# A change to a kernel

A Trainium2 kernel in raw Bass. Each change is traced through the code before it is run; then its result is given, and at the end why.

## The inputs

From the reference program:

~~~python
kernel_name = 'mk_prb_d1_jaxref_r8_32df17'
~~~

The reference program's inputs, by name, type and shape:

~~~text
L0_attn_x: float32 [8, 1024, 128]
L0_attn_W_off: float32 [128, 64]
L0_attn_b_off: float32 [64]
L0_attn_W_attn: float32 [128, 32]
L0_attn_b_attn: float32 [32]
L0_attn_W_out: float32 [128, 128]
L0_attn_b_out: float32 [128]
L0_ffn_router_w: float32 [8, 128]
L0_ffn_expert_bias: float32 [8]
L0_ffn_w1: float32 [8, 256, 128]
L0_ffn_w3: float32 [8, 256, 128]
L0_ffn_w2: float32 [8, 128, 256]
L0_ffn_sw1: float32 [2, 256, 128]
L0_ffn_sw3: float32 [2, 256, 128]
L0_ffn_sw2: float32 [2, 128, 256]
~~~

## The kernel

This version passes the check below. Parts that the changes do not touch are left out, as marked.

~~~python
from contextlib import ExitStack
import numpy as np
import concourse.bass as bass
from concourse import mybir
ALU = mybir.AluOpType
ACT = mybir.ActivationFunctionType
AX = mybir.AxisListType
F32 = mybir.dt.float32
F16 = mybir.dt.float16
I32 = mybir.dt.int32
I16 = mybir.dt.int16
U32 = mybir.dt.uint32
P = 128
BATCH, SEQ = 8, 1024
TOK = BATCH * SEQ
NT = TOK // P
BLK = 512
TPB = BLK // P
NB = TOK // BLK
TPS = SEQ // P
HEADS, POINTS = 8, 4
HP = HEADS * POINTS
E, NSH, HID = 8, 2, 256
NE = E + NSH
CHOICES = 2
PROJ = 2 * HP + E
# ... lines 27 to 29 left out
PAIRS = [(u, v) for u, lo, hi in RUNS for v in range(lo, hi)]
NPAIR = len(PAIRS)
# ... lines 32 to 49 left out
XS = 4096.0
WS = 64.0
EPS = 1e-5
LO16, HI16 = 16, 8
GRP = 8
NG = HP // GRP
W1, W3, W2 = 0, HID, 2 * HID
WCOL = 3 * HID
UNITS = TOK // BLK * NSH * 2
ROUND = 8
# ... lines 60 to 63 left out
SENT = NB // 2
LOW_BY_DVE = 4
HIGH_AT, LOW_AT = (5, 8), (8, 10)
DVE_TILES = 11
CSUM_BLOCK = 8
# ... lines 69 to 82 stand in the diff
FIRST_SORT = AW_TILES[0]
SECOND_SORT = [t for t in AW_TILES[1] if t not in FIRST_SORT]
SORT_ORDER = FIRST_SORT + SECOND_SORT + [t for t in range(NT) if t not in FIRST_SORT + SECOND_SORT]
# ... lines 86 to 107 left out
    job.place = q
# ... lines 109 to 114 left out
def constants():
# ... lines 116 to 124 left out
    away = np.zeros((P, NPAIR), np.float32)
# ... lines 126 to 182 left out
def layer_kernel(nc, x, wall, wproj, bproj, w_out, b_out, const, out, sorted_rows, y_rows):
    with ExitStack() as ctx:
        def sb(name, shape, dt):
            return ctx.enter_context(nc.sbuf_tensor(name, shape, dt))
        def sem(name):
            return ctx.enter_context(nc.semaphore(name))
        pAB = ctx.enter_context(nc.psum_tensor("pAB", [P, 4, 512], F32))
        pA, pB = pAB[:, 0:2, :], pAB[:, 2:4, :]
        pY = ctx.enter_context(nc.psum_tensor("pY", [P, 2, 512], F32))
        pV = ctx.enter_context(nc.psum_tensor("pV", [P, 2, 512], F32))
        base = sb("base", [P, NT, P], F32)
        rows = sb("rows", [P, NT, ROWW], I32)
        xT = sb("xT", [P, NB, TPB, 2, P], F16)
        wsp = sb("wsp", [P, 2, NE, WCOL], F16)
        whi, wlo = wsp[:, 0], wsp[:, 1]
        wraw = sb("wraw", [P, 2, W2], F32)
        proj = sb("proj", [P, NT, PROJ], F32)
        wp_raw = sb("wp_raw", [P, PROJ], F32)
        wp = sb("wp", [P, 2, PROJ], F16)
        bp = sb("bp", [P, PROJ], F32)
# ... lines 203 to 211 stand in the diff
        hotT = units[:, 2:6, :].bitcast(F16)
        hbuf = sb("hbuf", [P, 4, 512], F32)
        second = wsp[:, :, :, W2:WCOL].bitcast(F32)
# ... lines 215 to 217 left out
        for name, a in const.items():
            c[name] = sb("c_" + name, list(a.shape), a.dtype)
        hot = sb("hot", [P, 2, TPS, NG, LO16, GRP], F16)
        hot_row = hot[:].rearrange("p s t g b h -> p (s t g b h)")
        early = hot_row.bitcast(F32)
        stage = hot_row[:, 4 * TPB * 2 * P:].rearrange("p (r j s c) -> p r j s c", r=4, j=TPB, s=2)
        stats = early[:, 0:6 * NT].rearrange("p (t k) -> p t k", k=6)
        st = early[:, 6 * NT:14 * NT].rearrange("p (k t) -> p k t", t=NT)
        rt = early[:, 14 * NT:26 * NT].rearrange("p (k t) -> p k t", t=NT)
# ... lines 227 to 232 left out
        paired = free_lo[:, 256:1152].bitcast(F16).rearrange("p (g t) -> p g t", g=NPAIR)
        scan = free_lo[:, 1152:2944].rearrange("p (g t) -> p g t", g=NPAIR)
        place = free_hi[:, 0:NPAIR * NT].rearrange("p (g t) -> p g t", g=NPAIR)
        seg = sb("seg", [P, 3, NPAIR], F32)
        seg16 = sb("seg16", [P, 2, NPAIR], F16)
        segi = sb("segi", [P, 3, NPAIR], I32)
        seg_keep = sb("seg_keep", [P, 2, NPAIR], F32)
# ... lines 240 to 250 left out
        count = aw_row[:, 15 * P:16 * P]
# ... lines 252 to 278 left out
        yt = xT[:].rearrange("p i j s c -> p (i j s c)").bitcast(F32).rearrange("p (t c) -> p t c", c=P)
# ... lines 280 to 283 left out
        extra_w = early[:, 1728:1728 + NPAIR]
        tsel = small[:].rearrange("p r c -> p (r c)").bitcast(F16).rearrange("p (g c) -> p g c", g=BATCH * 2)
        rows16 = rows[:].bitcast(F16)
        rows32 = rows[:].bitcast(F32)
        meta32 = meta.bitcast(F32)
        xe16 = xe.bitcast(F16)
        xe32 = xe.bitcast(F32)
        pV16 = pV[:].bitcast(F16)
        pC16 = pY[:].bitcast(F16)[:, 1, :].rearrange("p (s c) -> p s c", s=2)
# ... lines 293 to 295 left out
        first_in = sem("first_in")
        const_in = sem("const_in")
        w_split_hi = sem("w_split_hi")
# ... lines 299 to 305 stand in the diff
        dv = sem("dv")
        var_ready = sem("var_ready")
        root_ready = sem("root_ready")
# ... lines 309 to 328 left out
        seg_done = sem("seg_done")
        count_ready = sem("count_ready")
        seg_kept = sem("seg_kept")
        extras_ready = sem("extras_ready")
        spread_ready = sem("spread_ready")
        sides_done = sem("sides_done")
# ... lines 335 to 341 stand in the diff
        offset_added = sem("offset_added")
        place_ready = sem("place_ready")
        place_done = sem("place_done")
        slot_ready = sem("slot_ready")
        ident_ready = sem("ident_ready")
        tab_ready = sem("tab_ready")
        tab_done = sem("tab_done")
# ... lines 349 to 384 left out
        n_const = len(const) + 1
# ... lines 386 to 392 left out
        def halves(i):
            if i % 2:
                return rows16[:, TPB * i:TPB * (i + 1), 0:2 * P].rearrange("p j (s c) -> p j s c", s=2)
# ... lines 396 to 402 left out
        def _(sp):
            for q in range(NQ):
                sp.dma_start(base_blk[:, NB // NQ * q:NB // NQ * (q + 1), :],
                             x_blk[NB // NQ * q:NB // NQ * (q + 1)].rearrange("i p w -> p i w")).then_inc(x_in[q], 16)
# ... lines 407 to 413 stand in the diff
            for k in range(SENT):
                sp.wait_ge(rows_lo, 2 * k + 1)
                sp.dma_start(xT[:, 2 * k].rearrange("p j s c -> p (j s) c"), stage[:, k % 4].rearrange("p j s c -> p (j s c)"),
                             transpose=True).then_inc(xt_in[k % 4], 16)
                sp.dma_start(rows[:, 2 * TPB * k:2 * TPB * k + TPB, 0:CW], stage[:, k % 4].rearrange("p j s c -> p j (s c)").bitcast(I32)
# ... lines 419 to 424 left out
            for m in range(APAIRS):
# ... lines 426 to 432 left out
                if m % 4 == 1:
# ... lines 434 to 436 left out
                    sp.dma_start(second[:, :, e, :], wall[e, :, W2:WCOL].rearrange("p (h c) -> p h c", h=2)).then_inc(w2_ready, 16)
# ... lines 438 to 444 left out
            def load_extra(a, landed):
                with sp.register(f"extra{a}") as tile:
                    sp.reg_load(tile, segi[0:1, 1, a:a + 1])
                    at = nc.s_assert_within(sp.snap(tile), 0, TILES - 1, skip_runtime_bounds_check_because="clamped")
                    sp.dma_start(xe[:, a - 1], sorted_tiles[bass.ds(at, 1)].rearrange("o p w -> p (o w)")).then_inc(landed, 16)
            sp.wait_ge(first_sorted, 16 * len(FIRST_SORT))
            sp.wait_ge(second_sorted, 16 * len(SECOND_SORT))
            sp.wait_ge(sorted_in, 16 * (NT - AW_ROWS))
# ... lines 453 to 469 left out
            sp.wait_ge(out_done, 16 * NB)
# ... lines 471 to 473 left out
        def _(pe):
            def turn(g, r):
# ... lines 476 to 484 left out
                for s in range(2):
                    for j in range(TPB):
                        mm = pe.transpose(pC16[:, s, j * P:(j + 1) * P], rows16[:, TPB * i + j, s * P:(s + 1) * P], c["ident"][:])
                mm.then_inc(turned, 1)
            def project(g, r):
# ... lines 490 to 498 left out
                if i == CSUM_BLOCK:
                    pe.wait_ge(const_in, 16 * n_const)
                    pe.matmul(pV[:, r % 2, 3 * P:4 * P], c["ones32"][:], wo[:], start=True, stop=True).then_inc(csum_done, 1)
                for j in range(TPB):
                    for m, (s, w) in enumerate(((0, 0), (0, 1), (1, 0), (1, 1))):
                        mm = pe.matmul(pV[:, r % 2, j * PROJ:(j + 1) * PROJ],
                                       xT[:, i, j, s, :],
                                       wp[:, w, :], start=(m == 0), stop=(m == 3))
                mm.then_inc(proj_done, 1)
            def routing_products(g, u):
                n = ROUND * g + u
                if n == SEG_UNIT:
                    pe.wait_ge(seg_ready, 1)
# ... lines 512 to 532 stand in the diff
                    pe.wait_ge(tsel_ready, 1)
                    pe.wait_ge(first_done, 2)
                    pe.wait_ge(seg_kept, 1)
                    for k in range(2):
                        mm = pe.matmul(pV[:, k, :], c["low_sel"][:],
                                       tsel[:, 8 * k:8 * k + 8, :].rearrange("p b c -> p (b c)"), start=True, stop=True)
                    mm.then_inc(table_done, 1)
            def first_products(b, u):
# ... lines 541 to 543 left out
                xi = lambda s: xT[:, bass.ds(2 * b + u // 4, 1), :, s, :].rearrange("p o j c -> p (o j) c")
                for bank, col in ((pA, W1), (pB, W3)):
                    w = slice(col + h * P, col + (h + 1) * P)
                    out4 = bank[:, u % 2, :].rearrange("p (j c) -> p j c", j=TPB)
                    pe.matmul(out4, whi[:, x, w], xi(0), start=True, stop=False)
                    pe.matmul(out4, whi[:, x, w], xi(1), start=False, stop=False)
                    mm = pe.matmul(out4, wlo[:, x, w], xi(0), start=False, stop=True)
                mm.then_inc(l1, 1)
            def second_products(b, u):
                n, i, x, h = 8 * b + u, 2 * b + u // 4, (u // 2) % 2, u % 2
# ... lines 554 to 565 stand in the diff
                m = ROUND * (g - ATT) + u
                pe.wait_ge(hot_turned[u % TURNS], 16 * (2 * (g - ATT) + u // TURNS + 1))
                if past(m, 2):
                    pe.wait_ge(v_read, m - 1)
                for k in range(2 * NG):
                    for s in range(2):
                        mm = pe.matmul(pV[:, u % 2, k * 64:(k + 1) * 64], hotT[:, u % TURNS, k * P:(k + 1) * P],
                                       table[:, bass.ds(2 * (g - ATT) + u // 4, 1), s, :].rearrange("p o c -> p (o c)"),
                                       start=(s == 0), stop=(s == 1))
                mm.then_inc(v_done, 1)
            def early_units(g, r):
                e = EARLY_AT.get(4 * g + r)
                if e is None:
                    return
                pe.wait_ge(w_split, e // 2 % 2 + 1)
# ... lines 581 to 595 stand in the diff
            straight(EARLY, ROUND * ATT, routing)
            pe.wait_ge(table_ready, 1)
            straight(ROUND * ATT, ROUND * (ATT + 1), both)
            rounds(pe, ATT + 1, UNITS // ROUND - 1, both)
# ... lines 600 to 644 left out
            def spread_sides():
                pe.wait_ge(spread_ready, 1)
                pe.wait_ge(v_read, APAIRS)
                for b in range(2):
                    mm = pe.matmul(pV[:, b, :], c["ones"][:], spread.rearrange("p t m -> p (t m)")[:, b * BLK:(b + 1) * BLK],
                                   start=True, stop=True)
                mm.then_inc(sides_done, 1)
            def r_turn(g, r):
# ... lines 653 to 660 left out
                for k in range(job.experts):
                    for s in range(2):
                        mm = pe.transpose(pT16[:, job.i % 2, k, s, :], xe16[:, 2 * job.i + k, s * P:(s + 1) * P], c["ident"][:])
                mm.then_inc(d_turn, 1)
            def r_first(g, r):
# ... lines 666 to 675 left out
                else:
                    pe.wait_ge(hf_done, UNITS)
                for bank, col, done in ((2 * (q % 2), W1, d_a), (2 * (q % 2) + 1, W3, d_l1)):
                    for k in range(job.experts):
                        x = lambda s: xrT[:, job.step, s, job.t % 2, :] if job.main else xeT[:, job.i % RING, k, s, :]
                        for h in range(2):
# ... lines 682 to 689 left out
                            mm = pe.matmul(o, lo, x(0), start=False, stop=True)
                            if job.main:
                                ready_first(job.t + 1, k, col + h * P)
                    mm.then_inc(done, 1)
                if q == 1:
                    spread_sides()
            def r_second(g, r):
# ... lines 697 to 703 left out
                else:
                    pe.wait_ge(y_read, NB)
                for k in range(job.experts):
                    o = pY[:, q % 2, k * P:(k + 1) * P]
                    for h in range(2):
# ... lines 709 to 713 left out
                        mm = pe.matmul(o, hbuf[:, q % 4, c0:c0 + P], w, start=(h == 0), stop=(h == 1))
# ... lines 715 to 718 left out
                mm.then_inc(d_l2, 1)
# ... lines 720 to 722 left out
        def _(act):
            for dst, src in [(wp_raw[:], wproj), (c["ident"][:], const["ident"]), (bp[:], bproj)]:
                act.dma_start(dst, src).then_inc(first_in, 16)
            def split_high(g, r):
                act.wait_ge(w_in[r], 16 * (g + 1))
                nc.scalar.activation(whi[:, bass.ds(2 * g + r, 1), 0:W2].rearrange("p o c -> p (o c)"),
                                     wraw[:, r, 0:W2], ACT.Copy, scale=WS).then_inc(w_split_hi, 1)
# ... lines 730 to 735 left out
            nc.scalar.activation(wp[:, 0, :], wp_raw[:], ACT.Copy, scale=WS).then_inc(wp_hi, 1)
            def normalise(g, r):
# ... lines 738 to 741 left out
                for j in range(TPB if i < DVE_TILES else TPB - 1):
                    t = TPB * i + j
                    a = nc.scalar.activation(xs[:, r, j, :], base[:, t, :], ACT.Identity, bias=st[:, 1, t:t + 1],
                                             scale=st[:, 7, t:t + 1])
                a.then_inc(xs_ready, 1)
            def turned_copy(g, r):
# ... lines 748 to 752 left out
                for s in range(2 if k < LOW_BY_DVE else 1):
                    a = nc.scalar.copy(xT[:, i, :, s, :], pC16[:, s, :].rearrange("p (j c) -> p j c", j=TPB))
                a.then_inc(xt_ready, 1)
            def later_roots(g, r):
                for k, step in ROOT_AT.items():
                    if 4 * g + r == step:
# ... lines 759 to 767 stand in the diff
                n = 8 * b + u
                act.wait_ge(l1, n + 1)
                if past(n, 2):
                    act.wait_ge(hf_done, n - 1)
                nc.scalar.activation((early_silu if is_early(n) else silu)[:, u % 2, :], pA[:, u % 2, :], ACT.Silu,
                                     scale=1 / (XS * WS)).then_inc(silu_done, 1)
            def early_units(g, r):
                e = EARLY_AT.get(4 * g + r)
                if e is not None:
                    silu_unit(0, e)
            pipeline(act, NB, 4, 4, [(0, normalise), (0, shared_high), (2, turned_copy), (0, later_roots), (4, early_units)])
            def exponentials(g, u):
# ... lines 780 to 789 stand in the diff
                if n == LOGIT_UNIT:
                    act.wait_ge(logit_ready, 1)
                    nc.scalar.activation(weight, weight, ACT.Exp).then_inc(logit_exp, 1)
                if n == ROWS_UNIT:
                    nc.scalar.copy(ident32[:], c["ident"][:]).then_inc(ident_ready, 1)
                    for r in range(4):
                        act.wait_ge(xt_in[r], 16 * (SENT // 4))
                    act.wait_ge(xt_ready, NB - SENT)
                    act.wait_ge(xt_low, NB - SENT - LOW_BY_DVE)
                    nc.scalar.copy(first_x[:].rearrange("p (b s) -> p b s", s=2), xT[:, 0:NB:2, 0, :, 0]).then_inc(first_done, 1)
                    act.wait_ge(first_done, 1)
                    for k in range(2 * BATCH):
                        a = nc.scalar.activation(tsel[:, k, :], c["high_mask"][:], ACT.Copy, scale=first_x[:, k:k + 1])
                    a.then_inc(first_done, 1)
# ... lines 804 to 811 stand in the diff
                    act.wait_ge(place_done, 1)
                    nc.scalar.activation(size, offsets, ACT.Abs).then_inc(size_ready, 1)
                if n == WHOLE_UNIT:
                    act.wait_ge(size_ready, 1)
                    nc.scalar.copy(whole, size).then_inc(size_ready, 1)
                if n == SIGN_UNIT:
                    nc.scalar.activation(signs, offsets, ACT.Sign).then_inc(size_ready, 1)
            def sums(g, u):
                m = ROUND * (g - ATT) + u
                act.wait_ge(v_read, m + 1)
                if past(m, 2):
                    act.wait_ge(attn_saved, m - 1)
                for t in range(2):
# ... lines 825 to 841 stand in the diff
            straight(ROUND * ATT, ROUND * (ATT + 1), both)
            rounds(act, ATT + 1, UNITS // ROUND, both)
            straight(UNITS, UNITS + 3, both)
            def r_xt(g, r):
# ... lines 846 to 851 left out
                if job.i >= RING:
                    act.wait_ge(d_l1, [j.place for j in JOBS if j.i == job.i - RING][0] + 1)
                nc.scalar.copy(xeT[:, job.i % RING, 0:job.experts], pT16[:, job.i % 2, 0:job.experts]).then_inc(d_xt, 1)
            def r_silu(g, r):
# ... lines 856 to 860 left out
                else:
                    act.wait_ge(hf_done, UNITS)
                    act.wait_ge(l2, UNITS)
                nc.scalar.activation(silu[:, q % 2, 0:job.cols], pAB[:, 2 * (q % 2), 0:job.cols], ACT.Silu,
                                     scale=1 / (XS * WS)).then_inc(d_silu, 1)
                if q == 1:
                    act.wait_ge(sides_done, 1)
                    nc.scalar.copy(sides.rearrange("p t k e -> p (t k e)"), pV[:].rearrange("p b c -> p (b c)")).then_inc(sides_ready, 1)
# ... lines 869 to 875 stand in the diff
                pool.sem_inc(pool_go, 1)
                low, high = (halves(i)[:, :, s, :] for s in (1, 0))
                nc.gpsimd.tensor_tensor(low, xs[:, r, :, :], high, ALU.subtract).then_inc(rows_lo, 1)
            pipeline(pool, NB, 4, 4, [(0, rows_low)])
            pool.wait_ge(const_in, 16 * n_const)
            nc.gpsimd.tensor_copy(rows[:, :, DEST], c["dest"][:]).then_inc(meta_init, 1)
            pool.wait_ge(cw_pair, 1)
            for m, (choice, k) in enumerate(((5, 8), (4, 9))):
                nc.gpsimd.tensor_tensor(r8[:, choice], r8[:, choice], rt[:, k, :].unsqueeze(2).broadcast_to([P, NT, E]),
                                        ALU.mult).then_inc(cw_part, 1)
# ... lines 886 to 892 left out
            for n, t in enumerate(SORT_ORDER):
                if n < AW_ROWS:
                    pool.wait_ge(hf_done, PACE_FROM + n * (AW_UNIT - PACE_FROM) // AW_ROWS)
                else:
                    pool.wait_ge(hf_done, AW_UNIT + (n - AW_ROWS) * (PACE_FROM + PACE - AW_UNIT) // (NT - AW_ROWS))
# ... lines 898 to 900 left out
            def r_send(job):
                t = job.t
                pool.wait_ge(d_y, max(job.place, LAST_EXTRA) + 1)
# ... lines 904 to 909 left out
            pool.wait_ge(out_done, 16 * NB)
# ... lines 911 to 914 left out
        def _(dve):
            v = nc.vector
            steps = [0]
            def then(ins):
                steps[0] += 1
                ins.then_inc(dv, 1)
                dve.wait_ge(dv, steps[0])
            def split_low(g, r):
                row = lambda a: a[:, bass.ds(2 * g + r, 1), 0:W2].rearrange("p o c -> p (o c)")
                dve.wait_ge(w_split_hi, 2 * g + r + 1)
                v.scalar_tensor_tensor(row(wlo), wraw[:, r, 0:W2], WS, row(whi), ALU.mult, ALU.subtract).then_inc(w_split, 1)
            def block_statistics(i):
                if i % (NB // NQ) == 0:
                    dve.wait_ge(x_in[i // (NB // NQ)], 16)
                for t in range(TPB * i, TPB * (i + 1)):
                    ins = v.bn_stats(stats[:, t, :], base[:, t, :])
                ins.then_inc(stats_done, 1)
            def variances(k):
# ... lines 933 to 940 left out
                v.tensor_scalar(st[:, 4, part], st[:, 2, part], 1.0 / P / (2 * XS) ** 2, EPS / (2 * XS) ** 2,
                                ALU.mult, ALU.add).then_inc(var_ready, 1)
            def scales(part):
# ... lines 944 to 949 left out
                v.scalar_tensor_tensor(row(1), row(0), -0.5, row(7), ALU.mult, ALU.mult).then_inc(scaled, 1)
# ... lines 951 to 955 left out
            dve.wait_ge(wp_hi, 1)
            v.scalar_tensor_tensor(wp[:, 1, :], wp_raw[:], WS, wp[:, 0, :], ALU.mult, ALU.subtract).then_inc(small_split, 1)
# ... lines 958 to 960 left out
            def later_parts(g, r):
# ... lines 962 to 969 left out
                    block_statistics(later)
                if i == 4:
# ... lines 972 to 980 stand in the diff
                    t = TPB * i + TPB - 1
                    dve.wait_ge(scaled, PART_OF[i] + 1)
                    dve.wait_ge(rows_lo, i - 3)
                    then(v.tensor_scalar(xs[:, r, TPB - 1, :], base[:, t, :], st[:, 7, t:t + 1], st[:, 1, t:t + 1], ALU.mult, ALU.add))
# ... lines 985 to 989 left out
            def read_projections(g, r):
                i = 4 * g + r
                dve.wait_ge(proj_done, i + 1)
                if i == CSUM_BLOCK:
                    dve.wait_ge(csum_done, 1)
                    v.tensor_scalar(csum[:], pV[:, CSUM_BLOCK % 2, 3 * P:4 * P], 1 / XS, None, ALU.mult)
                v.scalar_tensor_tensor(proj[:, bass.ds(TPB * i, TPB), :],
                                       pV[:, r % 2, 0:TPB * PROJ].rearrange("p (j c) -> p j c", c=PROJ), 1 / (XS * WS),
                                       bp[:].unsqueeze(1).broadcast_to([P, TPB, PROJ]),
                                       ALU.mult, ALU.add).then_inc(proj_read, 1)
# ... lines 1000 to 1003 left out
            def turned_low(g, r):
                i = 4 * g + r
                k = i // 2
                if i % 2 and k >= LOW_BY_DVE:
                    dve.wait_ge(turned, k + 1)
                    dve.wait_ge(xt_ready, k + 1)
                    v.tensor_copy(xT[:, i, :, 1, :], pC16[:, 1, :].rearrange("p (j c) -> p j c", j=TPB)).then_inc(xt_low, 1)
            def hf_unit(b, u):
# ... lines 1012 to 1015 left out
                v.scalar_tensor_tensor(hbuf[:, u % 4, :], pB[:, u % 2, :], 1 / (XS * WS),
                                       (early_silu if is_early(n) else silu)[:, u % 2, :], ALU.mult, ALU.mult).then_inc(hf_done, 1)
# ... lines 1018 to 1023 left out
            def add_shared(b, u):
# ... lines 1025 to 1029 left out
                v.scalar_tensor_tensor(row, pY[:, u // 4, :], 1.0, row, ALU.mult, ALU.add).then_inc(y_read, 1)
            shared_parts = [(0, hf_unit, 0, UNITS), (4, add_shared, 0, UNITS)]
            unit = [EARLY]
            def shared_unit():
                straight(unit[0], unit[0] + 1, shared_parts)
                unit[0] += 1
            dve.wait_ge(proj_read, NB)
# ... lines 1037 to 1050 left out
            v.tensor_tensor(rt[:, 4, :], rt[:, 2, :], rt[:, 0, :], ALU.subtract).then_inc(gap_ready, 1)
# ... lines 1052 to 1056 left out
            shared_unit()
            first_pair = 0
            for u, lo, hi in RUNS:
                n = hi - lo
                ins = v.tensor_tensor(paired[:, first_pair:first_pair + n], member[:, lo:hi],
                                      member[:, u:u + 1].broadcast_to([P, n, NT]), ALU.mult)
                first_pair += n
            then(ins)
            shared_unit()
            flat = paired.rearrange("p g t -> p (g t)")
            v.memset(seg16[:, 0, 0:1], 0.0)
            then(v.tensor_tensor_scan(scan.rearrange("p g t -> p (g t)"), flat, flat, 0.0, ALU.add, ALU.max))
# ... lines 1069 to 1078 stand in the diff
                dve.wait_ge(row_in[r], 16 * (SENT // 4))
                dve.wait_ge(xt_in[r], 16 * (SENT // 4))
            then(v.tensor_tensor(halves4, weight4[:, :, :, 0:2], weight4[:, :, :, 2:4], ALU.max))
            then(v.tensor_tensor(wmax[:, 0], halves4[:, :, :, 0], halves4[:, :, :, 1], ALU.max))
# ... lines 1083 to 1088 stand in the diff
            then(v.tensor_reduce(tab_f[:], tab_scr, AX.X, ALU.add))
            v.tensor_copy(tab16[:], tab_f[:, 0:2]).then_inc(tab_ready, 1)
            shared_unit()
            v.tensor_tensor(weight4, weight4, wide4(wmax[:, 0]), ALU.subtract).then_inc(logit_ready, 1)
            shared_unit()
            fl = [a.rearrange("p (t k) -> p t k", k=HP) for a in fl16]
            idx3 = idx.rearrange("p (t k) -> p t k", k=HP)
            for r in range(4):
# ... lines 1097 to 1107 stand in the diff
                then(v.tensor_copy(words[:, 2 + h, :], part(0, h)))
            for h in range(2):
                then(v.tensor_tensor(words[:, h, :], words[:, h, :], words[:, 2 + h, :], ALU.bitwise_or))
            then(v.tensor_scalar(words[:, 1, :], words[:, 1, :], 2 * HALF * FIELD, None, ALU.logical_shift_left))
            then(v.tensor_tensor(words[:, 0, :], words[:, 0, :], words[:, 1, :], ALU.bitwise_or))
            v.memset(seg[:, 2, 1:2], 0.0).then_inc(tsel_ready, 1)
            shared_unit()
            assert unit[0] >= LOGIT_UNIT
# ... lines 1116 to 1118 left out
            assert unit[0] >= PLACE_UNIT
            dve.wait_ge(place_done, 1)
            v.tensor_copy(slot[:], pV[:, 1, 256:256 + NT]).then_inc(slot_ready, 1)
# ... lines 1122 to 1138 left out
            for k in range(2):
                ins = v.tensor_tensor(table[:, 4 * k:4 * k + 4].rearrange("p b s c -> p (b s) c"),
                                      pV[:, k, :].rearrange("p (g c) -> p g c", g=8), same, ALU.mult)
            ins.then_inc(table_ready, 1)
# ... lines 1143 to 1156 left out
            v.memset(seg[:, 0, 0:1], 0.0).then_inc(scratch_free, 1)
            shared_unit()
            def one_hot(g, u):
# ... lines 1160 to 1163 left out
                src = proj_i16[:, bass.ds(TPS * batch, TPS), 0:HP].rearrange("p t (g h) -> p t g h", h=GRP)
                for k in range(LO16 // 4 * (u % 4), LO16 // 4 * (u % 4 + 1)):
                    ins = v.tensor_scalar(hot[:, (u // 4 + 1) % 2, :, :, k, :], src, float(k), None, ALU.is_equal)
                if u % 4 == 3:
                    ins.then_inc(hot_ready, 1)
            def weighted_high(g, u):
# ... lines 1170 to 1178 left out
                src = proj_i16[:, tiles, HP:2 * HP].rearrange("p t (g h) -> p t g h", h=GRP)
                w = proj[:, tiles, HP:2 * HP].rearrange("p t (g h) -> p t g h", h=GRP)
                for k in range(HI16 // 4 * quarter, HI16 // 4 * (quarter + 1)):
                    ins = v.scalar_tensor_tensor(aw[:, (u + 2) // 4 % 2, :, :, k, :], src, float(k), w, ALU.is_equal, ALU.mult)
                if quarter == 3:
                    ins.then_inc(aw_ready, 1)
            def weigh(g, u):
# ... lines 1186 to 1188 left out
                if u % 4 == 0:
                    dve.wait_ge(aw_ready, 2 * (g - ATT) + (u // 4 + 1))
                dve.wait_ge(v_done, m + 1)
                v.tensor_tensor(parts[:, u % 2].rearrange("p t c -> p (t c)"), pV[:, u % 2, :],
                                aw[:, u // 4, 2 * (u % 4):2 * (u % 4) + 2].rearrange("p t g a h -> p (t g a h)"),
                                ALU.mult).then_inc(v_read, 1)
# ... lines 1195 to 1205 left out
            def extra_table():
                f = lambda k: seg[:, k, :]
                dve.wait_ge(seg_kept, 1)
# ... lines 1209 to 1214 left out
                v.scalar_tensor_tensor(active[:], f(0), 0.0, f(1), ALU.is_gt, ALU.mult).then_inc(extras_ready, 1)
            def spread_out(g, u):
                if ROUND * g + u == SPREAD_UNIT:
                    for r in range(TURNS):
                        dve.wait_ge(hot_turned[r], 16 * (BATCH - 1))
                    v.tensor_tensor(spread, c["ident"][:, 0:TILES].unsqueeze(2).broadcast_to([P, TILES, 2 * E]),
                                    tab_f[:, 2:2 + 2 * E].unsqueeze(1).broadcast_to([P, TILES, 2 * E]),
                                    ALU.mult).then_inc(spread_ready, 1)
            start, end = ROUND * ATT, UNITS
            both = shared_parts[:1] + [(0, one_hot, start + 4, end - 4), (2, weigh, start, end),
# ... lines 1225 to 1240 left out
            def r_hf(g, r):
# ... lines 1242 to 1247 left out
                v.scalar_tensor_tensor(hbuf[:, q % 4, 0:job.cols], pAB[:, 2 * (q % 2) + 1, 0:job.cols], 1 / (XS * WS), silu[:, q % 2, 0:job.cols],
                                       ALU.mult, ALU.mult).then_inc(d_hf, 1)
                if q == 1:
                    extra_table()
            def side_products(g, r):
                job = JOBS[UNROLL * g + r]
                if job.main and job.turns:
# ... lines 1255 to 1259 left out
                    v.tensor_tensor(side_scr[:, job.step % 2], meta32[:, 2 * job.step:2 * job.step + 2, 0:E].unsqueeze(2).broadcast_to([P, 2, 2, E]),
                                    sides[:, 2 * job.step:2 * job.step + 2], ALU.mult).then_inc(side_parts, 1)
# ... lines 1262 to 1266 left out
            def extra_shares(g, r):
# ... lines 1268 to 1271 left out
                for k in range(job.experts):
                    a = 2 * job.i + k + 1
                    v.tensor_tensor(extra_w[:, a:a + 1], xe32[:, a - 1, CW + COMER[a]:CW + COMER[a] + 1], active[:, a:a + 1],
                                    ALU.mult).then_inc(extra_parts, 1)
            def y_first(g, r):
                job = JOBS[UNROLL * g + r]
# ... lines 1278 to 1284 stand in the diff
                        dve.wait_ge(d_y, q)
                    v.scalar_tensor_tensor(yt[:, job.t], pY[:, q % 2, 0:P], share_w[:, job.t, 0:1], yt[:, job.t],
                                           ALU.mult, ALU.add).then_inc(y_half, 1)
                else:
# ... lines 1289 to 1291 left out
                    row = yt[:, bass.ds(extra_tile[a], 1)].rearrange("p o c -> p (o c)")
                    v.scalar_tensor_tensor(row, pY[:, q % 2, 0:P], extra_w[:, a:a + 1], row, ALU.mult, ALU.add
                                           ).then_inc(y_half if job.experts == 2 else d_y, 1)
            def y_second(g, r):
                job = JOBS[UNROLL * g + r]
                q = job.place
# ... lines 1298 to 1300 left out
                if job.main:
                    v.scalar_tensor_tensor(yt[:, job.t], pY[:, q % 2, P:2 * P], share_w[:, job.t, 1:2], yt[:, job.t],
                                           ALU.mult, ALU.add).then_inc(d_y, 1)
# ... lines 1304 to 1311 left out
            def r_attention(g, r):
                q = UNROLL * g + r
                for tile in range(ADDS * q, min(ADDS * (q + 1), NT)):
                    ins = add_attention(tile)
                    if tile % TPB == TPB - 1:
                        ins.then_inc(attn_added, 1)
            dve.wait_ge(y_read, NB)
# ... lines 1319 to 1321 left out
def kernel(**inputs):
# ... lines 1323 to 1332 left out
    const = constants()
# ... lines 1334 to 1350 left out
~~~

## The check

Each version is built for the chip and then run in the instruction-level simulator with its race detector on. The run must end, and the outputs must be finite and agree with the reference within bounds. A version can fail by a data race, a semaphore race, a deadlock, NaN or inf, wrong values, a read of memory that it has not written, or a refusal by the build. The simulator fills memory that was never written with NaN and refuses most reads of bytes that still belong to an earlier tile.

## Change 1, to the kernel above

~~~diff
--- before.py
+++ after.py
@@ -69,14 +69,15 @@
 ATT = 4
 APAIRS = NT // 2
 TURNS = 4
-EARLY = 5
-EARLY_AT = {6 + 2 * e: e for e in range(EARLY)}
-ROWS_UNIT = 9
-GAP_UNIT, SEG_UNIT, TAB_UNIT, PLACE_UNIT, TABLE_UNIT = 8, 12, 13, 16, 17
+EARLY = 4
+EARLY_AT = {6: 0, 8: 1, 10: 2, 11: 3}
+ROWS_UNIT = 8
+GAP_UNIT, SEG_UNIT, TAB_UNIT, PLACE_UNIT, TABLE_UNIT = 7, 11, 13, 16, 17
+RANK_UNIT = 12
 OFFSET_UNIT, LOGIT_UNIT, ABS_UNIT, WHOLE_UNIT, SIGN_UNIT = 12, 15, 16, 17, 18
 SPREAD_UNIT = UNITS - 4
 REG_LOAD = 4
-PACE_FROM, PACE = 14, 45
+PACE_FROM, PACE = 13, 46
 AW_WORDS = 2 * TPS * HI16 * HP
 AW_AT = NT * P // 2
 AW_TILES = [list(range((AW_AT + AW_WORDS // 2 * k) // ROWW, -(-(AW_AT + AW_WORDS // 2 * (k + 1)) // ROWW))) for k in range(2)]
@@ -203,9 +204,7 @@
         wo = sb("wo", [P, P], F32)
         csum = sb("csum", [P, P], F32)
         ident32 = sb("ident32", [P, P], F32)
-        bo_raw = sb("bo_raw", [P, P], F32)
-        bo = sb("bo", [P, P], F16)
-        share = sb("share", [P, P], F16)
+        bo = sb("bo", [P, P], F32)
         units = sb("units", [P, 6, 512], F32)
         silu = units[:, 0:2, :]
         xs = units[:, 0:4, :].rearrange("p r (j c) -> p r j c", j=TPB)
@@ -299,7 +298,6 @@
         w_split = sem("w_split")
         w2_ready = sem("w2_ready")
         wp_hi = sem("wp_hi")
-        share_set = sem("share_set")
         small_split = sem("small_split")
         pool_go = sem("pool_go")
         stats_done = sem("stats_done")
@@ -335,7 +333,7 @@
         sides_ready = sem("sides_ready")
         side_parts = sem("side_parts")
         share_ready = sem("share_ready")
-        y_cleared = sem("y_cleared")
+        y_biased = sem("y_biased")
         y_half = sem("y_half")
         extra_parts = sem("extra_parts")
         offset_ready = sem("offset_ready")
@@ -407,7 +405,7 @@
                 if q == NQ // 2 - 1:
                     for r in range(2):
                         sp.dma_start(wraw[:, r, 0:W2], wall[r, :, 0:W2]).then_inc(w_in[r], 16)
-            for dst, src in [(wo[:], w_out), (bo_raw[:], b_out.broadcast_to([P, P]))] + [(c[k][:], const[k]) for k in const if k != "ident"]:
+            for dst, src in [(wo[:], w_out), (bo[:], b_out.broadcast_to([P, P]))] + [(c[k][:], const[k]) for k in const if k != "ident"]:
                 sp.dma_start(dst, src).then_inc(const_in, 16)
             for r in range(2):
                 sp.dma_start(second[:, :, r, :], wall[r, :, W2:WCOL].rearrange("p (h c) -> p h c", h=2)).then_inc(w2_ready, 16)
@@ -512,21 +510,25 @@
                     pe.matmul(pV[:, 0, 0:NPAIR], c["before"][:], seg16[:, 1, :], start=True, stop=False)
                     pe.matmul(pV[:, 0, 0:NPAIR], c["ones"][:], seg16[:, 0, :], start=False, stop=True)
                     pe.matmul(pV[:, 0, 32:32 + NPAIR], c["ones"][:], seg16[:, 0, :], start=True, stop=True)
-                    pe.matmul(pV[:, 1, 32:32 + NPAIR], c["ones"][:], seg16[:, 0, :], start=True, stop=True)
-                    pe.matmul(pV[0:NPAIR, 1, P:2 * P], seg16[:, 1, :], c["ones"][:], start=True, stop=True).then_inc(seg_done, 1)
+                    pe.matmul(pV[0:NPAIR, 0, P:2 * P], seg16[:, 1, :], c["ones"][:], start=True, stop=True).then_inc(seg_done, 1)
+                if n == RANK_UNIT:
+                    pe.wait_ge(ident_ready, 1)
+                    pe.wait_ge(place_ready, 1)
+                    for a in range(NPAIR):
+                        pe.matmul(pV[:, 1, 256:256 + NT], ident32[:], place[:, a, :], start=(a == 0), stop=False, skip_group_check=True)
                 if n == TAB_UNIT:
                     pe.wait_ge(tab_ready, 1)
                     for k in range(2):
                         pe.matmul(pV[0:1, 0, (k + 2) * P:(k + 2) * P + 2 * WORDS], tab16[:, k:k + 1],
                                   c["pack"][:].rearrange("p s w -> p (s w)"), start=True, stop=True)
                     pe.wait_ge(count_ready, 1)
-                    pe.matmul(pV[:, 1, 64:64 + NPAIR], count[0:NPAIR, :], c["away"][0:NPAIR, :], start=True, stop=True).then_inc(tab_done, 1)
+                    pe.matmul(pV[:, 0, 64:64 + NPAIR], count[0:NPAIR, :], c["away"][0:NPAIR, :], start=True, stop=True).then_inc(tab_done, 1)
                 if n == PLACE_UNIT:
-                    pe.wait_ge(ident_ready, 1)
                     pe.wait_ge(seg_kept, 1)
-                    pe.wait_ge(place_ready, 1)
+                    pe.wait_ge(offset_added, 2)
                     for a in range(NPAIR):
-                        mm = pe.matmul(pV[:, 1, 256:256 + NT], ident32[:], place[:, a, :], start=(a == 0), stop=(a == NPAIR - 1))
+                        mm = pe.matmul(pV[:, 1, 256:256 + NT], ident32[:], scan[:, a, :], start=False, stop=(a == NPAIR - 1),
+                                       skip_group_check=True)
                     mm.then_inc(place_done, 1)
                 if n == TABLE_UNIT:
                     pe.wait_ge(slot_ready, 1)
@@ -554,12 +556,9 @@
                 if u % 4 == 0 and past(i, 2):
                     pe.wait_ge(y_read, i - 1)
                 pe.wait_ge(hf_done, n + 1)
-                if u % 4 == 0:
-                    pe.matmul(pY[:, u // 4, :].rearrange("p (j c) -> p j c", j=TPB), share[:],
-                              bo[:].unsqueeze(1).broadcast_to([P, TPB, P]), start=True, stop=False, skip_group_check=True)
                 for j in range(TPB):
                     o, t = pY[:, u // 4, j * P:(j + 1) * P], slice(j * P, (j + 1) * P)
-                    mm = pe.matmul(o, hbuf[:, u % 4, t], second[:, h, x, :], start=False,
+                    mm = pe.matmul(o, hbuf[:, u % 4, t], second[:, h, x, :], start=(u % 4 == 0 and j == 0),
                                    stop=(u % 4 == 3), skip_group_check=True)
                 mm.then_inc(l2, 1)
             def pick(g, u):
@@ -581,15 +580,11 @@
                 first_products(0, e)
                 if e >= 3:
                     pe.wait_ge(w2_ready, 16 * NSH)
-                    pe.wait_ge(small_split, 2)
-                    pe.wait_ge(share_set, 1)
                     second_products(0, e - 3)
             pe.wait_ge(small_split, 1)
             pipeline(pe, NB, 4, 4, [(0, turn), (2, project), (2, early_units)])
             pe.wait_ge(w_split, NSH)
             pe.wait_ge(w2_ready, 16 * NSH)
-            pe.wait_ge(small_split, 2)
-            pe.wait_ge(share_set, 1)
             shared = [(0, first_products, 0, UNITS), (3, second_products, 0, UNITS)]
             routing = shared[:1] + [(0, routing_products, 0, UNITS)] + shared[1:]
             both = shared[:1] + [(2, pick, ROUND * ATT, UNITS)] + shared[1:]
@@ -759,9 +754,6 @@
                         root(k)
             def shared_high(g, r):
                 i = 4 * g + r
-                if i == CSUM_BLOCK:
-                    act.wait_ge(const_in, 16 * n_const)
-                    nc.scalar.copy(bo[:], bo_raw[:]).then_inc(wp_hi, 1)
                 if i in HIGH_AT:
                     split_high(0, HIGH_AT.index(i))
             def silu_unit(b, u):
@@ -780,10 +772,10 @@
                 n = ROUND * g + u
                 if n == SEG_UNIT:
                     act.wait_ge(seg_done, 1)
-                    nc.scalar.copy(count[0:NPAIR, :], pV[0:NPAIR, 1, P:2 * P]).then_inc(count_ready, 1)
+                    nc.scalar.copy(count[0:NPAIR, :], pV[0:NPAIR, 0, P:2 * P]).then_inc(count_ready, 1)
                 if n == TAB_UNIT + 1:
                     act.wait_ge(tab_done, 1)
-                    nc.scalar.copy(seg_keep[:], pV[:, 1, 32:96].rearrange("p (k g) -> p k g", k=2)[:, :, 0:NPAIR]).then_inc(seg_kept, 1)
+                    nc.scalar.copy(seg_keep[:], pV[:, 0, 32:96].rearrange("p (k g) -> p k g", k=2)[:, :, 0:NPAIR]).then_inc(seg_kept, 1)
                 if n == GAP_UNIT:
                     act.wait_ge(gap_ready, 1)
                     nc.scalar.activation(rt[:, 5, :], rt[:, 4, :], ACT.Exp).then_inc(gap_exp, 1)
@@ -804,8 +796,9 @@
                 for half in range(2):
                     if n == OFFSET_UNIT + half:
                         act.wait_ge(offset_ready, 1)
+                        act.wait_ge(place_ready, 1)
                         for a in range(NPAIR // 2 * half, NPAIR // 2 * (half + 1)):
-                            ins = nc.scalar.activation(place[:, a, :], scan[:, a, :], ACT.Identity, bias=seg[:, 0, a:a + 1])
+                            ins = nc.scalar.activation(scan[:, a, :], paired[:, a, :], ACT.Copy, scale=seg[:, 0, a:a + 1])
                         ins.then_inc(offset_added, 1)
                 if n == ABS_UNIT:
                     act.wait_ge(clipped, 1)
@@ -825,17 +818,18 @@
                     a = nc.scalar.activation(unread[:, 2 * (u % 2) + t, :], parts[:, u % 2, t, :], ACT.Copy,
                                              accum_out=attn_all[:, bass.ds(2 * m + t, 1)])
                 a.then_inc(attn_saved, 1)
-            def clear_rows(g, u):
+            act.wait_ge(const_in, 16 * n_const)
+            def bias_rows(g, u):
                 if u % 2:
                     i = 4 * (g - ATT) + u // 2
-                    nc.scalar.activation(yt[:, bass.ds(TPB * i, TPB)], c["ident"][:].unsqueeze(1).broadcast_to([P, TPB, P]),
-                                         ACT.Copy, scale=0.0).then_inc(y_cleared, 1)
+                    nc.scalar.activation(yt[:, bass.ds(TPB * i, TPB)], bo[:].unsqueeze(1).broadcast_to([P, TPB, P]),
+                                         ACT.Copy).then_inc(y_biased, 1)
             def routed_high(g, u):
                 if u % 4 == 1:
                     split_high(g - (ATT - 1), u // 4)
             shared = [(0, silu_unit, 0, UNITS)]
             routing = shared[:1] + [(0, exponentials, 0, UNITS)] + shared[1:]
-            both = shared + [(3, sums, ROUND * ATT, UNITS), (0, clear_rows, ROUND * ATT, UNITS),
+            both = shared + [(3, sums, ROUND * ATT, UNITS), (0, bias_rows, ROUND * ATT, UNITS),
                              (0, routed_high, ROUND * ATT, UNITS)]
             straight(EARLY, ROUND * ATT, routing)
             act.wait_ge(scratch_free, 1)
@@ -869,7 +863,6 @@
             pipeline(act, NJOB, UNROLL, NJOB // UNROLL, [(0, r_xt), (2, r_silu)])
         @block.gpsimd
         def _(pool):
-            nc.gpsimd.memset(share[:], 2.0 / P).then_inc(share_set, 1)
             def rows_low(g, r):
                 i = 4 * g + r
                 pool.wait_ge(rows_hi, i + 1)
@@ -972,9 +965,6 @@
                     variances(2)
                 if i == 8:
                     variances(3)
-                if i == 11:
-                    dve.wait_ge(wp_hi, 2)
-                    v.tensor_tensor(bo[P // 2:P, :], bo_raw[P // 2:P, :], bo[P // 2:P, :], ALU.subtract).then_inc(small_split, 1)
             def rows_high(g, r):
                 i = 4 * g + r
                 if i >= DVE_TILES:
@@ -1069,10 +1059,12 @@
             then(v.tensor_copy(seg16[:, 0, 1:NPAIR], scan[:, 0:NPAIR - 1, NT - 1]))
             v.tensor_tensor(seg16[:, 1, :], scan[:, :, NT - 1], seg16[:, 0, :], ALU.subtract).then_inc(seg_ready, 1)
             shared_unit()
+            v.tensor_tensor(place, scan, paired, ALU.mult).then_inc(place_ready, 1)
             dve.wait_ge(gap_exp, 1)
             then(v.tensor_scalar(rt[:, 6, :], rt[:, 5, :], 1.0, None, ALU.add))
             then(v.reciprocal(rt[:, 8, :], rt[:, 6, :]))
             v.tensor_tensor(rt[:, 9, :], rt[:, 8, :], rt[:, 5, :], ALU.mult).then_inc(cw_pair, 1)
+            shared_unit()
             weight4 = weight.rearrange("p t (h k) -> p t h k", k=POINTS)
             wide4 = lambda a: a.unsqueeze(3).broadcast_to([P, NT, HEADS, POINTS])
             for r in range(4):
@@ -1083,6 +1075,7 @@
             shared_unit()
             assert unit[0] >= SEG_UNIT
             dve.wait_ge(seg_done, 1)
+            dve.wait_ge(count_ready, 1)
             v.scalar_tensor_tensor(seg[:, 0, :], pV[:, 0, 0:NPAIR], -1.0, seg16[:, 0, :], ALU.add, ALU.subtract).then_inc(offset_ready, 1)
             then(v.scalar_tensor_tensor(tab_scr, pV[:, 0, 32:32 + NPAIR].unsqueeze(1).broadcast_to([P, 2 + 2 * E, NPAIR]),
                                         c["tile_start"][:], c["pair_step"][:], ALU.is_le, ALU.mult))
@@ -1097,11 +1090,9 @@
                 dve.wait_ge(row_in[r], 16 * (SENT // 4))
             v.tensor_scalar(offsets, offsets, 127.5, -128.0, ALU.min, ALU.max).then_inc(clipped, 1)
             shared_unit()
-            assert unit[0] > OFFSET_UNIT + 1
-            dve.wait_ge(offset_added, 2)
-            v.tensor_tensor(place, place, paired, ALU.mult).then_inc(place_ready, 1)
             assert unit[0] >= TAB_UNIT
             dve.wait_ge(tab_done, 1)
+            dve.wait_ge(seg_kept, 1)
             part = lambda k, h: pV[0:1, 0, (k + 2) * P + h * WORDS:(k + 2) * P + (h + 1) * WORDS]
             for h in range(2):
                 v.tensor_scalar(words[:, h, :], part(1, h), float(2 ** FIELD), None, ALU.mult)
@@ -1278,7 +1269,7 @@
                 q = job.place
                 dve.wait_ge(d_l2, q + 1)
                 if q == 0:
-                    dve.wait_ge(y_cleared, NB)
+                    dve.wait_ge(y_biased, NB)
                 if job.main:
                     dve.wait_ge(share_ready, job.step + 1)
                     if q == LAST_EXTRA + 1:
~~~

### Trace

1. The diff, in order.
 - Constants: EARLY 5→4, EARLY_AT {6,8,10,11}, ROWS_UNIT 8, GAP 7, SEG 11, new RANK_UNIT 12, PACE_FROM 13 / PACE 46.
 - SBUF: `bo_raw`, fp16 `bo` and `share` go; an fp32 `bo` stays. `share_set` goes and `y_cleared` becomes `y_biased`.
 - SP: `b_out` lands in `bo`, still on `const_in`.
 - PE: count and the col-64 result move from pV bank 1 to bank 0, and the col-32 product's copy in bank 1 goes; a RANK step and a rewritten PLACE step accumulate in bank 1, cols 256:320; the share matmul goes from `second_products`; waits on `small_split` 2 and `share_set` go.
 - ACT: the `bo` copy goes; reads move to bank 0; offset writes `scan` from `paired`; `bias_rows` replaces `clear_rows`; a `const_in` wait is moved.
 - Pool: the `share` memset goes.
 - DVE: the `bo` subtract goes; `place` is written early; one `shared_unit` is added; waits on `count_ready` and `seg_kept` are added; the `offset_added` wait goes.

2. Sizes. `paired` takes 896 fp32 words = 1792 fp16 elements and `scan` takes 1792 words. NT = 64, so NPAIR = 28. Bank 0 then holds 0:28, 32:60, 64:92, 128:256, and 256 and 384 upward for the packed words. None overlap. `seg_keep` reads 32:96 as two 32-wide groups and keeps 28 of each: exactly the two written ranges.

3. Early units. Does EARLY = 4 leave a second product missing or doubled? PE calls `second_products(0, e - 3)` only for e = 3, so unit 0. `straight(4, ...)` with lag 3 begins at unit 1. Before, e = 3 and 4 gave units 0 and 1, then 5-3 = 2. The counts meet.
   The weight wait `e // 2 % 2 + 1` is 2 for e = 2, at step 10 as before. Unit 3 now comes at step 11, three steps after unit 1 instead of four. Its bank u%2 = 1 needs unit 1 consumed. PE runs step 11 at pipeline time 13 and ACT runs unit 1's silu at time 12 (lag 4). ACT's own work at that time needs at most PE turn 10, already issued. The DVE stage list is left out; a block there would need it to demand projection 12 or later before `hf_unit` 1, which nothing printed shows.

4. Unit 4 now uses `silu[:, 0]`, which overlaps `xs[:, 0]` (block 12), if `is_early` follows EARLY. ACT reaches it after `turned_copy` of the last block, which follows PE transposes of finished rows. `hf_done` guards the alternation. Its xT block is 4//4 = 1, already read by PE's own project(1). No overlap remains.

5. DVE counts. Let A be `unit[0]` at the SEG assert. EARLY is one less and one `shared_unit` is added before it, so A is unchanged; the old assert gives A ≥ 12. Then `seg_ready` is at A-3, `place_ready` at A-2, `tab_ready` at A, `logit_ready` at A+1 and the words at A+3.
   With A = 12: PE step 11 waits on `seg_ready` (DVE has finished units below 9), which is satisfiable. DVE waits for `seg_done` after unit 11; PE issues `first_products(11)` before its seg block. `count_ready` comes from ACT step 11 after silu 11. ACT step 12 waits on `offset_ready`, which needs only ACT step 11. PE step 12 waits on `place_ready`, set earlier, and on `ident_ready` from ACT step 8. PE step 13 waits on `tab_ready`. ACT step 14 waits on `tab_done` and sets `seg_kept`; DVE asks for it at 15, after hf 14. PE step 16 waits on `seg_kept` and `offset_added` 2 (ACT steps 12, 13). No cycle.

6. GAP: ACT step 7 waits on `gap_ready`; at least two printed `shared_unit` calls lie between it and `seg_ready` at 9, so DVE needs at most unit 6 before it. DVE's `gap_exp` wait at 10 then closes.

7. Bank 0 conflicts. PE seg products, then ACT reads the count after `seg_done`. DVE reads cols 0:28 and 32:60 only after `dve.wait_ge(count_ready, 1)`, so the two readers are apart. PE writes again at TAB after `tab_ready`, behind all three reads. ACT reads 32:96 after `tab_done`; DVE reads the words after `dve.wait_ge(seg_kept, 1)`. PE's next write is TABLE, after `tsel_ready` and `seg_kept`. The Trainium skill says reads against reads also collide per bank and quadrant; the two new waits cover that.

8. Bank 1 accumulation. RANK issues 28 matmuls, start only at a = 0. PLACE issues 28 more with start=False. Could a start clear the bits in between? The matmuls of units 12 to 16 go to pAB, pY and pV bank 0; the `away` product, formerly in bank 1, was moved. The Trainium skill limits what `first_mm` clears to its own bank, so RANK's sums survive. DVE reads slots after `place_done`; TABLE waits on `slot_ready`. Both groups carry skip_group_check.

9. Arithmetic. Before: sum of (scan + offset)·paired. Now: sum of scan·paired plus sum of offset·paired. Identical integers in fp32. The ACT Copy takes a [P,1] scale, as the `tsel` activations do, reading fp16 `paired` and writing fp32 `scan`.

10. Overwriting `scan`. Its DVE readers are the seg16 lines and the `place` multiply. ACT waits on `place_ready`, set by the last of them. `scan` and `paired` are complete through `then` before that multiply. PE reads after `offset_added` 2. With DVE's `offset_added` wait gone, reuse of `seg[:, 0]` or scratch is held by `dve.wait_ge(place_done, 1)`, behind PE and so behind ACT; the tsel memset touches `seg[:, 2]` only.

11. `place` in `free_hi` is now written at A-2 rather than by ACT at step 12. The definition of `free_hi` and its other views are left out, so an older tenant cannot be excluded, but no printed line reads such a view there.

12. Shared product. With start only at u%4 == 0 and j = 0, the whole bank's bits clear; j = 1..3 find clear bits and overwrite; u = 1..3 add. The early unit 0 writes pY bank 0, while the transposes use pY bank 1. Correct.

13. Bias. `share` (2/128) against 64 high and 64 low rows summed to one bias. Now `yt` starts as `bo`. Each token belongs to one pair and hence one sorted row, so the bias enters once, provided the omitted lines add `yt` unscaled as they add its products. `bias_rows` fires on odd u for units 32..63: 16 increments, i = 0..15, matching the wait for NB. Operands are [P,4,128] on both sides.

14. Removed waits. ACT still passes `const_in` before `straight`, ahead of `high_mask` and `bo`; the total is len(const) - 1 + 2 DMAs = n_const. DVE lost the order it had through `wp_hi` 2, but `csum_done` follows PE's `const_in` wait, so `tile_start` and `pair_step` are covered. `wp_hi` and `small_split` now reach 1, and the printed waits ask 1.

15. Pool pacing ends at 13 + 46 = 59 as before; only the first threshold moves. The slot wait is left out.

16. Weighing: no certain fault was met. The riskiest new access is ACT overwriting `scan` in place, closed by `act.wait_ge(place_ready, 1)`; next is the open group in bank 1, closed by moving the other products to bank 0. Left over are the hidden layout of `free_hi` and the hidden DVE early stage. The forecast is a pass.

Verdict before the run: it passes the check (chance of passing: 80 in 100).

### Result

The version passed the check.

## Why change 1 passed

A near version failed with a data race:

~~~text
PsumBankConflict: PSUM bank conflict (core 0): PE WRITE(pV) and the earlier Activation READ(pV) both use PSUM bank 7, partitions 0-31, and nothing orders them: the earlier instruction is Activation instruction #113 and engine PE is only synchronized with Activation instructions through #111.
Prior Instruction I-13707 : ACT TensorCopy wait:S[seg_done]>=1 out=[dt.float32@work_set+1920:[[2048, 28], [1, 128]]] in=[dt.float32@pV_set+640:[[1024, 28], [1, 128]]]  update:S[count_ready]++1
[cut]
~~~

From that version to this one:

~~~diff
--- before.py
+++ after.py
@@ -511,6 +511,5 @@
                     pe.matmul(pV[:, 0, 0:NPAIR], c["ones"][:], seg16[:, 0, :], start=False, stop=True)
                     pe.matmul(pV[:, 0, 32:32 + NPAIR], c["ones"][:], seg16[:, 0, :], start=True, stop=True)
-                    pe.matmul(pV[:, 1, 32:32 + NPAIR], c["ones"][:], seg16[:, 0, :], start=True, stop=True)
-                    pe.matmul(pV[0:NPAIR, 1, P:2 * P], seg16[:, 1, :], c["ones"][:], start=True, stop=True).then_inc(seg_done, 1)
+                    pe.matmul(pV[0:NPAIR, 0, P:2 * P], seg16[:, 1, :], c["ones"][:], start=True, stop=True).then_inc(seg_done, 1)
                 if n == RANK_UNIT:
                     pe.wait_ge(ident_ready, 1)
@@ -524,5 +523,5 @@
                                   c["pack"][:].rearrange("p s w -> p (s w)"), start=True, stop=True)
                     pe.wait_ge(count_ready, 1)
-                    pe.matmul(pV[:, 1, 64:64 + NPAIR], count[0:NPAIR, :], c["away"][0:NPAIR, :], start=True, stop=True).then_inc(tab_done, 1)
+                    pe.matmul(pV[:, 0, 64:64 + NPAIR], count[0:NPAIR, :], c["away"][0:NPAIR, :], start=True, stop=True).then_inc(tab_done, 1)
                 if n == PLACE_UNIT:
                     pe.wait_ge(seg_kept, 1)
@@ -560,5 +559,5 @@
                 for j in range(TPB):
                     o, t = pY[:, u // 4, j * P:(j + 1) * P], slice(j * P, (j + 1) * P)
-                    mm = pe.matmul(o, hbuf[:, u % 4, t], second[:, h, x, :], start=(u % 4 == 0),
+                    mm = pe.matmul(o, hbuf[:, u % 4, t], second[:, h, x, :], start=(u % 4 == 0 and j == 0),
                                    stop=(u % 4 == 3), skip_group_check=True)
                 mm.then_inc(l2, 1)
@@ -774,8 +773,8 @@
                 if n == SEG_UNIT:
                     act.wait_ge(seg_done, 1)
-                    nc.scalar.copy(count[0:NPAIR, :], pV[0:NPAIR, 1, P:2 * P]).then_inc(count_ready, 1)
+                    nc.scalar.copy(count[0:NPAIR, :], pV[0:NPAIR, 0, P:2 * P]).then_inc(count_ready, 1)
                 if n == TAB_UNIT + 1:
                     act.wait_ge(tab_done, 1)
-                    nc.scalar.copy(seg_keep[:], pV[:, 1, 32:96].rearrange("p (k g) -> p k g", k=2)[:, :, 0:NPAIR]).then_inc(seg_kept, 1)
+                    nc.scalar.copy(seg_keep[:], pV[:, 0, 32:96].rearrange("p (k g) -> p k g", k=2)[:, :, 0:NPAIR]).then_inc(seg_kept, 1)
                 if n == GAP_UNIT:
                     act.wait_ge(gap_ready, 1)
@@ -1077,4 +1076,5 @@
             assert unit[0] >= SEG_UNIT
             dve.wait_ge(seg_done, 1)
+            dve.wait_ge(count_ready, 1)
             v.scalar_tensor_tensor(seg[:, 0, :], pV[:, 0, 0:NPAIR], -1.0, seg16[:, 0, :], ALU.add, ALU.subtract).then_inc(offset_ready, 1)
             then(v.scalar_tensor_tensor(tab_scr, pV[:, 0, 32:32 + NPAIR].unsqueeze(1).broadcast_to([P, 2 + 2 * E, NPAIR]),
@@ -1093,4 +1093,5 @@
             assert unit[0] >= TAB_UNIT
             dve.wait_ge(tab_done, 1)
+            dve.wait_ge(seg_kept, 1)
             part = lambda k, h: pV[0:1, 0, (k + 2) * P + h * WORDS:(k + 2) * P + (h + 1) * WORDS]
             for h in range(2):
~~~

The easiest place to break was the pV bank that now stays open between units. RANK_UNIT starts `pV[:, 1, 256:256 + NT]` from `place`, and PLACE_UNIT continues it with `start=False` from `scan`, so no other `start=True` may land in that bank in between, and every other access to it has to be ordered against these matmuls.

The near version left the count in bank 1: `pe.matmul(pV[0:NPAIR, 1, P:2 * P], ...)`, read by `nc.scalar.copy(count[0:NPAIR, :], pV[0:NPAIR, 1, P:2 * P])`. Its RANK matmuls wait only for `ident_ready` and `place_ready`, not for `count_ready`. The message names that ACT copy (`wait:S[seg_done]>=1`, `update:S[count_ready]++1`) against a PE write to pV in bank 7; the writer is a RANK matmul, since these are PE's only writes to that bank between `seg_done` and its own wait for `count_ready`.

The near version's `away` product, also in bank 1, came between RANK and PLACE, and its `start=True` would by the Trainium skill's zero-region rule clear the sums' bits (not run).

Here count, `away` and the 32:60 product are in bank 0. There PE's next write waits for `tab_ready`, which DVE raises after `dve.wait_ge(count_ready, 1)`; that same wait keeps DVE's reads apart from ACT's. `dve.wait_ge(seg_kept, 1)` separates the second pair of readers.

The shared product's `j == 0` start is a separate correction: a start at each j would clear the earlier j's bits.

On a chip. No chip run of this version is shown, and a pass in the simulator leaves that open.

The trace in hindsight. The forecast was right. Steps 7 and 8 decided it: they follow the bank 0 order and the open bank 1 group. Step 7 treats the bank 0 readers in full, but neither step names the near version's race, ACT's count read against RANK's writes; moving that read to bank 0 removes it.
Step 9's "Identical integers in fp32" also needs the values to stay within the integers that fp32 holds exactly, which the step does not check.
Steps 3, 11, 13 and 15 rest partly on left-out lines: the DVE early stage, `free_hi`, the use of `yt`, and the slot wait. The pass settles these for the simulator.
Step 15's "only the first threshold moves" does not follow: every threshold with `n < AW_ROWS` is computed from `PACE_FROM`, so later ones in that branch can move too. The pass does not depend on it.

To carry over. When a PSUM accumulation is split over two units, list every other read and write of that bank and quadrant until it closes, reads by other engines just before its first matmul included; find the wait or the other bank that separates each access by another engine, and let no other `start=True` land in that bank in between.
